# A change to a kernel

A Trainium2 kernel in raw Bass. Each change is traced through the code before it is run; then its result is given, and at the end why.

## The inputs

From the reference program:

~~~python
kernel_name = 'mk_adaln_d1_jaxref_r4_b4c9d0'
~~~

The reference program's inputs, by name, type and shape:

~~~text
L0_attn_x: float32 [1, 4096, 256]
L0_attn_Wq: float32 [256, 256]
L0_attn_bq: float32 [256]
L0_attn_Wk: float32 [256, 256]
L0_attn_bk: float32 [256]
L0_attn_Wv: float32 [256, 256]
L0_attn_bv: float32 [256]
L0_attn_Wo: float32 [256, 256]
L0_attn_bo: float32 [256]
L0_ffn_gate_w: float32 [256, 8]
L0_ffn_gate_b: float32 [8]
L0_ffn_W1: float32 [8, 256, 1024]
L0_ffn_b1: float32 [8, 1024]
L0_ffn_W2: float32 [8, 1024, 256]
L0_ffn_b2: float32 [8, 256]
L0_c: float32 [1, 256]
L0_wmod: float32 [256, 1536]
~~~

## The kernel

This version passes the check below. Parts that the changes do not touch are left out, as marked.

~~~python
from contextlib import ExitStack
import concourse.bass as bass
from concourse import mybir
ALU = mybir.AluOpType
ACT = mybir.ActivationFunctionType
AX = mybir.AxisListType
F32 = mybir.dt.float32
BF16 = mybir.dt.bfloat16
U32 = mybir.dt.uint32
I32 = mybir.dt.int32
P = 128
S = 4096
D = 256
KD = D // P
H = 16
HD = D // H
GH = 4
G = H // GH
NT = S // P
C = 512
NC = S // C
CB = C // P
# ... lines 23 to 25 left out
PARTS = 3 * HD
E = 8
# ... lines 28 to 33 stand in the diff
ROOM_UP = 70.0
ROOM_DOWN = 60.0
# ... lines 36 to 39 left out
def stack_runs(order, rows=STACK):
# ... lines 41 to 48 left out
def load_stack(eng, to, parts, order, heads, tokens, done, rows=STACK):
    for row, of, n in stack_runs(order, rows):
        eng.dma_start(to[row:row + n], parts[of:of + n, heads, tokens]).then_inc(done, 16)
class Tally:
    def __init__(self, sem, base=0):
        self.sem, self.base, self.n = sem, base, 0
    def inc(self, ins):
        self.n += 1
        return ins.then_inc(self.sem, 1)
    def wait(self, eng):
        eng.wait_ge(self.sem, self.base + self.n)
def attention_inputs(nc, dram, keep):
    with ExitStack() as ctx:
        def sb(name, shape, dt):
            return ctx.enter_context(nc.sbuf_tensor(name, shape, dt))
        def psum(name, shape, dt):
            return ctx.enter_context(nc.psum_tensor(name, shape, dt))
        def sem(name):
            return ctx.enter_context(nc.semaphore(name))
        ident, gates, v, mod_cols = keep["ident"], keep["gates"], keep["v"], keep["mod_cols"]
# ... lines 69 to 113 left out
        dve_step = sem("dve_step")
        act_step = sem("act_step")
        pool_step = sem("pool_step")
# ... lines 117 to 137 left out
        block = ctx.enter_context(nc.Block())
        @block.sync
        def _(sp):
# ... lines 141 to 145 left out
            sp.wait_ge(pool_step, 2)
            sp.dma_start(dram["k_parts"][PARTS:PARTS + 3].rearrange("r h s -> (r h) s"),
                         ones_rows[:]).then_inc(ones_stored, 16)
            with sp.Fori(0, NC // 2) as it:
                for u in range(2):
                    for n, (parts, name, kept) in enumerate(
# ... lines 152 to 154 left out
                        sp.dma_start(to.rearrange("(a d) h s -> (d h) a s", a=3 * KD),
                                     parts[:, u].rearrange("p a m s -> p (a m) s")).then_inc(kept[u], 16)
            sp.wait_ge(ones_stored, 16)
            for u in range(2):
                sp.wait_ge(k_stored[u], 16 * (NC // 2 + 1))
                sp.wait_ge(q_stored[u], 16 * (NC // 2 + 1))
        @block.gpsimd
        def _(pool):
            nc.gpsimd.memset(ones_rows[:], 1.0).then_inc(pool_step, 1)
            nc.gpsimd.memset(ones[:], 1.0).then_inc(pool_step, 1)
            pool.wait_ge(pool_step, 2)
            nc.gpsimd.affine_select(out=keep["ident"][:], in_=ones[:], compare_op=ALU.is_equal, fill=0.0,
                                    base=0, pattern=[[-1, P]], channel_multiplier=1).then_inc(pool_step, 1)
            nc.gpsimd.affine_select(out=keep["ident_bf"][:], in_=ones[:], compare_op=ALU.is_equal, fill=0.0,
                                    base=0, pattern=[[-1, P]], channel_multiplier=1).then_inc(pool_step, 1)
# ... lines 170 to 172 left out
            nc.gpsimd.affine_select(out=keep["mask_kq"][:], in_=keep["mask_kq"][:], compare_op=ALU.is_ge, fill=MASKED,
                                    base=0, pattern=[[1, P]], channel_multiplier=-1).then_inc(pool_step, 1)
            nc.gpsimd.affine_select(out=keep["mask_qk"][:], in_=keep["mask_qk"][:], compare_op=ALU.is_ge, fill=MASKED,
                                    base=0, pattern=[[-1, P]], channel_multiplier=1).then_inc(pool_step, 1)
# ... lines 177 to 183 left out
        def _(act):
# ... lines 185 to 233 left out
        def _(pe):
# ... lines 235 to 359 left out
def score_shifts(nc, dram, keep):
    with ExitStack() as ctx:
        def sb(name, shape, dt):
            return ctx.enter_context(nc.sbuf_tensor(name, shape, dt))
        def psum(name, shape, dt):
            return ctx.enter_context(nc.psum_tensor(name, shape, dt))
        def sem(name):
            return ctx.enter_context(nc.semaphore(name))
# ... lines 368 to 371 left out
        HH = H // KD
        RING = 4
# ... lines 374 to 397 left out
        pool_step = sem("sh_pool_step")
# ... lines 399 to 403 left out
        dve_step = sem("sh_dve_step")
# ... lines 405 to 410 left out
        stored = sem("sh_stored")
        block = ctx.enter_context(nc.Block())
# ... lines 413 to 419 left out
        def _(sp):
            load(sp, 1, "q_parts")
            load_stack(sp, keep["k_rows"][:, 0:GH * S].rearrange("r (h s) -> r h s", h=GH), dram["k_parts"], K_TERM,
                       slice(0, GH), slice(0, S), keep["k_in"])
            for part in range(3):
                sp.wait_ge(parts_ready, part + 1)
                to = dram["q_parts"][PARTS + part].rearrange("h (t s) -> (h t) s", s=P)
                sp.dma_start(to.rearrange("(n p) s -> p n s", p=P), parts[:, part]).then_inc(stored, 16)
            sp.wait_ge(stored, 16 * 3)
        @block.gpsimd
        def _(pool):
            nc.gpsimd.memset(own[:], 1.0).then_inc(pool_step, 1)
            nc.gpsimd.memset(ones[:], 1.0).then_inc(pool_step, 1)
            pool.wait_ge(pool_step, 1)
            nc.gpsimd.affine_select(out=own[:], in_=own[:], compare_op=ALU.is_ge, fill=0.0, base=0,
                                    pattern=[[-HD, HH]], channel_multiplier=1).then_inc(pool_step, 1)
            pool.wait_ge(pool_step, 3)
            nc.gpsimd.affine_select(out=own[:], in_=own[:], compare_op=ALU.is_ge, fill=0.0, base=HD - 1,
                                    pattern=[[HD, HH]], channel_multiplier=-1).then_inc(pool_step, 1)
        @block.scalar
        def _(act):
            load(act, 0, "k_parts")
            for part in range(TOKEN_PARTS):
                for n in range(2):
                    act.wait_ge(high_in[n][part], 16 * KD)
                    if part >= 2:
                        act.wait_ge(norms_ready, part - 1)
                    nc.scalar.activation(square[n][:, part % 2], high[n][:, :, part * W:(part + 1) * W],
                                         ACT.Square).then_inc(squared, 1)
            act.wait_ge(bound2_ready, 1)
            nc.scalar.activation(bound[:], bound2[:], ACT.Sqrt).then_inc(bound_ready, 1)
# ... lines 451 to 536 left out
def row_maxima(nc, dram, keep):
    with ExitStack() as ctx:
        def sb(name, shape, dt):
            return ctx.enter_context(nc.sbuf_tensor(name, shape, dt))
        def psum(name, shape, dt):
            return ctx.enter_context(nc.psum_tensor(name, shape, dt))
        def sem(name):
            return ctx.enter_context(nc.semaphore(name))
        ident, ident_bf, mask = keep["ident"], keep["ident_bf"], keep["mask_qk"]
        U = GH * CB
# ... lines 547 to 554 left out
        chunk = sb("mx_chunk", [P, U], F32)
# ... lines 556 to 566 left out
        stored = sem("mx_stored")
# ... lines 568 to 570 left out
        GROUP_UNITS = units_before(NC) - GH
# ... lines 572 to 574 left out
        block = ctx.enter_context(nc.Block())
        @block.sync
        def _(sp):
            sp.sem_inc(stored, 16)
            needed = sp.value_load(keep["too_wide"][0:1, 0:1], min_val=0, max_val=1)
            with sp.If(needed > 0):
                with sp.Fori(0, G) as g:
                    with sp.Fori(0, NC) as tile:
                        r = g * NC + tile
                        sp.wait_ge(turned, r + 1)
                        load_stack(sp, q_rows[:], dram["q_parts"], Q_TERM, bass.ds(g * GH, GH),
                                   bass.ds(tile * C, C), q_in, rows=ROWS)
                        load_stack(sp, k_rows[:], dram["k_parts"], K_TERM, bass.ds(g * GH, GH),
                                   slice(0, S), k_in, rows=ROWS)
                        sp.wait_ge(cut, r * CUT + CUT + 1)
                        for part in range(3):
                            to = dram["q_parts"][PARTS + part, bass.ds(g * GH, GH), bass.ds(tile * C, C)]
                            sp.dma_start(to.rearrange("h (j q) -> h j q", q=P), parts[:, part, :]).then_inc(stored, 16)
                        sp.wait_ge(stored, r * 48 + 64)
                        sp.sem_inc(written, 1)
# ... lines 595 to 692 left out
def attention(nc, dram, keep):
    with ExitStack() as ctx:
        def sb(name, shape, dt):
            return ctx.enter_context(nc.sbuf_tensor(name, shape, dt))
        def psum(name, shape, dt):
            return ctx.enter_context(nc.psum_tensor(name, shape, dt))
        def sem(name):
            return ctx.enter_context(nc.semaphore(name))
        ident, ident_bf, mask, v, mixed = (keep[n] for n in ("ident", "ident_bf", "mask_kq", "v", "mixed"))
        CT = 32
        RING = CB
# ... lines 704 to 738 left out
        block = ctx.enter_context(nc.Block())
        @block.sync
        def _(sp):
# ... lines 742 to 764 left out
        def _(pool):
# ... lines 766 to 771 left out
            with pool.Fori(0, G) as g:
                def copy(n, kb, slot):
                    pool.wait_ge(pv_done, n + 1)
                    pool.sem_inc(slot_free, 1)
# ... lines 776 to 789 left out
        def _(pe):
# ... lines 791 to 818 left out
            pe.sem_inc(turned, 1)
            pe.sem_inc(pv_done, LAG)
# ... lines 821 to 823 left out
            with pe.Fori(0, G) as g:
                def tile_steps(tile, last):
# ... lines 826 to 832 left out
                    waiting = [(0, RING - 1, False), (0, 0, False)]
                    for i, (j, first, slot) in enumerate(steps):
# ... lines 835 to 842 left out
                        waiting.append((first, slot, i == 0))
# ... lines 844 to 855 left out
        def _(act):
            nc.scalar.activation(warm[:], ident[:, 0:1], ACT.Exp).then_inc(exped, 1)
            act.sem_inc(exped, 3)
            with act.Fori(0, G) as g:
                def exponentials(n, first, slot):
                    for half in range(2):
# ... lines 862 to 865 left out
                        nc.scalar.activation(probs[:, slot, heads, first:C], ps_s[:, half, :, first:C],
                                             ACT.Exp).then_inc(exped, 1)
# ... lines 868 to 878 left out
        def _(dve):
            nc.vector.memset(probs[:, RING - 1], 0.0).then_inc(ready, 1)
            nc.vector.memset(out_T[:], 0.0).then_inc(out_read, 1)
            dve.sem_inc(normed, 2)
            with dve.Fori(0, G) as g:
                def tile_out(tile, last):
                    n = dve.snap(g * GROUP_STEPS + steps_before(tile))
                    r = g * NC + tile
                    dve.wait_ge(pv_done, n + tile * CB + (len(first_steps(last)) + 2 * LAG))
                    dve.wait_ge(turned, r + 2)
                    nc.vector.tensor_copy(out_T[:], ps_o[:]).then_inc(out_read, 1)
                    dve.wait_ge(turned, r + 3)
                    heads = ps_t[:].rearrange("p j (h c) -> p j h c", h=GH)
                    nc.vector.reciprocal(inv[:], heads[:, :, :, HD]).then_inc(inverted, 1)
                    dve.wait_ge(inverted, r + 1)
                    to = mixed[:, bass.ds(tile * CB, CB), bass.ds(g * (GH * HD), GH * HD)]
                    nc.vector.tensor_tensor(to.rearrange("p j (h d) -> p j h d", h=GH), heads[:, :, :, 0:HD],
                                            inv[:].unsqueeze(3).to_broadcast([P, CB, GH, HD]),
                                            ALU.mult).then_inc(normed, 1)
                over_tiles(dve, tile_out)
def route(nc, dram, keep):
    with ExitStack() as ctx:
        def sb(name, shape, dt):
            return ctx.enter_context(nc.sbuf_tensor(name, shape, dt))
        def psum(name, shape, dt):
            return ctx.enter_context(nc.psum_tensor(name, shape, dt))
# ... lines 905 to 911 stand in the diff
        gate_w = sb("rt_gate_w", [P, KD, E], F32)
# ... lines 913 to 928 left out
        top = [sb(f"rt_top_{i}", [P, CB], F32) for i in range(2)]
        least = sb("rt_least", [P, CB], F32)
        order = sb("rt_order", [P, E], F32)
        both = sb("rt_both", [P, CB, E], BF16)
# ... lines 933 to 950 stand in the diff
        run = [sb(f"rt_run_{i}", [P, E], F32) for i in range(2)]
# ... lines 952 to 961 stand in the diff
        ps_t = psum("rt_ps_t", [P, KD, C], F32)
# ... lines 963 to 966 left out
        pool_step = sem("rt_pool_step")
        dve_step = sem("rt_dve_step")
# ... lines 969 to 976 left out
        sum_ready = sem("rt_sum_ready")
# ... lines 978 to 982 left out
        h_kept = sem("rt_h_kept")
# ... lines 984 to 991 stand in the diff
        pick_step = sem("rt_pick_step")
# ... lines 993 to 999 left out
        block = ctx.enter_context(nc.Block())
        def pairs(eng, body, begin, end):
            with eng.Fori(begin, end) as it:
                for u in range(2):
                    body(it * 2 + u, u, it)
# ... lines 1005 to 1018 stand in the diff
                             ).then_inc(keep["weights_in"], 16)
            def load_w2(e):
                e = bass.ds(e, 1)
                sp.dma_start(keep["w2"][:, e].rearrange("p e f d -> p (e f) d"),
                             dram["W2"][e].rearrange("e (f p) d -> p (e f) d", p=P)
                             ).then_inc(keep["weights_in"], 16)
# ... lines 1025 to 1041 stand in the diff
                           allow_small_or_imprecise_dtypes=True).then_inc(pool_step, 1)
            nc.gpsimd.iota(starts_at[:], pattern=[[P, NT]], base=0, channel_multiplier=0,
                           allow_small_or_imprecise_dtypes=True).then_inc(pool_step, 1)
            nc.gpsimd.iota(queue_start[:], pattern=[[QROWS, E]], base=0, channel_multiplier=0,
                           allow_small_or_imprecise_dtypes=True).then_inc(pool_step, 1)
            nc.gpsimd.iota(queue_end[:], pattern=[[QROWS, E]], base=0, channel_multiplier=0,
                           allow_small_or_imprecise_dtypes=True).then_inc(pool_step, 1)
            nc.gpsimd.memset(zeros[:], 0.0).then_inc(pool_step, 1)
# ... lines 1050 to 1061 stand in the diff
                                        bo_gated[:].unsqueeze(1).to_broadcast([P, CB, D]),
                                        ALU.add).then_inc(x_biased, 1)
            def scatter(c, u):
                pool.wait_ge(rows_placed, c + 1)
                pool.sem_inc(may_scatter, 1)
                for j in range(CB):
                    for i in range(2):
                        pool.indirect_dma_start(
                            dram["queue"], bass.IndirectOffsetOnAxis(ap=row_int[:, u, j, i:i + 1], axis=0),
                            xs[:, u, j, :], None).then_inc(scattered[u], 16)
# ... lines 1072 to 1079 left out
            for u in range(2):
                pool.wait_ge(scattered[u], PAIRS * SCATTERS)
        @block.tensor
        def _(pe):
            pe.wait_ge(w_in, 16 * 5)
            nc.tensor.transpose(ps_t[:, 0, 0:E * FF], b1_rows[:], ident[0:E * FF, 0:E * FF]).then_inc(b1_turned, 1)
            pe.wait_ge(bias_ready, 1)
# ... lines 1087 to 1093 stand in the diff
                for k in range(KD):
                    for j in range(CB):
# ... lines 1096 to 1144 left out
        def _(act):
# ... lines 1146 to 1150 left out
                          ).then_inc(w_in, 16)
# ... lines 1152 to 1158 stand in the diff
            act.sem_inc(xs_ready, CB)
            act.wait_ge(dve_step, 1)
# ... lines 1161 to 1165 left out
            def normalise(c, u, it):
                act.wait_ge(var_ready, c + 1)
                nc.scalar.activation(std[:], mean_var[:, :, 1], ACT.Sqrt, bias=eps[:, 0:1]).then_inc(std_ready, 1)
                act.wait_ge(norm_ready, c + 1)
# ... lines 1170 to 1176 stand in the diff
                act.wait_ge(scored, c + 1)
# ... lines 1178 to 1186 left out
                chunk_steps(u, u, 0)
# ... lines 1188 to 1195 stand in the diff
            step = Tally(dve_step)
            step.inc(nc.vector.memset(eps[:], EPS))
            dve.sem_inc(sum_ready, 2)
            dve.sem_inc(o_read, 1)
            dve.sem_inc(score_kept, 1)
            dve.wait_ge(w_in, 16 * 5)
            STEPS = 2
            first = step.n
            def sum_chunk(c, u):
                step = Tally(dve_step, c * STEPS + first)
                dve.wait_ge(projected, c + 2)
                nc.vector.tensor_tensor(gated[:], ps_o[:], gates[:, 0, :].unsqueeze(1).to_broadcast([P, CB, D]),
                                        ALU.mult).then_inc(o_read, 1)
                dve.wait_ge(o_read, c + 2)
                dve.wait_ge(x_biased, c + 1)
                chunk = mixed[:, bass.ds(c * CB, CB), :]
                nc.vector.tensor_tensor(chunk, gated[:], x_now[:, u], ALU.add).then_inc(sum_ready, 1)
                dve.wait_ge(sum_ready, c + 3)
                dve.sem_inc(sum_seen, 1)
# ... lines 1215 to 1220 left out
                dve.sem_inc(stats_seen, 1)
# ... lines 1222 to 1227 left out
                nc.vector.scalar_tensor_tensor(out=shift[:], in0=mean_var[:, :, 0], scalar=-1.0, in1=rstd[:],
                                               op0=ALU.mult, op1=ALU.mult).then_inc(norm_ready, 1)
                assert step.n == STEPS
            def route_chunk(c, u):
                step = Tally(pick_step, c * PICK_STEPS)
                blocks = bass.ds(c * CB, CB)
# ... lines 1234 to 1237 left out
                nc.vector.tensor_tensor(score[:], ps_g[:, 0:CB * E].rearrange("p (j e) -> p j e", e=E),
                                        gate_b[:].unsqueeze(1).to_broadcast([P, CB, E]),
                                        ALU.add).then_inc(score_kept, 1)
                dve.wait_ge(score_kept, c + 2)
                values = score
                for i in range(2):
                    step.inc(nc.vector.tensor_reduce(top[i][:], values[:], AX.X, ALU.max))
                    step.wait(dve)
                    step.inc(nc.vector.tensor_tensor(equal[:], values[:], wide(top[i][:]), ALU.is_equal))
                    step.wait(dve)
                    step.inc(nc.vector.tensor_tensor(equal[:], equal[:], experts, ALU.mult))
                    step.wait(dve)
# ... lines 1250 to 1255 stand in the diff
                                                                in1=score[:], op0=ALU.mult, op1=ALU.add))
                        step.wait(dve)
# ... lines 1258 to 1264 stand in the diff
                step.wait(dve)
                nc.vector.tensor_tensor(queue_end[:], queue_end[:], ps_r[:, CB * E:(CB + 1) * E], ALU.add
                                        ).then_inc(count_read, 1)
                for i in range(2):
                    step.inc(nc.vector.tensor_tensor(equal[:], rank[:], pick[i][:, blocks], ALU.mult))
                    step.wait(dve)
# ... lines 1271 to 1294 stand in the diff
                                             starts_at[:].unsqueeze(1).to_broadcast([P, E, NT]), ALU.is_gt))
            step.wait(dve)
            step.inc(nc.vector.tensor_reduce(tiles[:], filled, AX.X, ALU.add))
            step.wait(dve)
            sums, n, reach = tiles, 0, 1
            while reach < E:
                to = run[n % 2]
                step.inc(nc.vector.tensor_copy(to[:, 0:reach], sums[:, 0:reach]))
                step.inc(nc.vector.tensor_tensor(to[:, reach:], sums[:, reach:], sums[:, 0:E - reach], ALU.add))
                step.wait(dve)
                sums, n, reach = to, n + 1, reach * 2
            step.inc(nc.vector.tensor_tensor(start[:], sums[:], tiles[:], ALU.subtract))
# ... lines 1307 to 1344 stand in the diff
        def sb(name, shape, dt):
            return ctx.enter_context(nc.sbuf_tensor(name, shape, dt))
        def psum(name, shape, dt):
            return ctx.enter_context(nc.psum_tensor(name, shape, dt))
        def sem(name):
            return ctx.enter_context(nc.semaphore(name))
# ... lines 1351 to 1357 stand in the diff
        y = sb("ex_y", [P, 2, D], F32)
# ... lines 1359 to 1361 left out
        ps_y = [psum(f"ex_ps_y_{u}", [P, C], F32) for u in range(2)]
# ... lines 1363 to 1368 left out
        h_turned = sem("ex_h_turned")
# ... lines 1370 to 1376 stand in the diff
                for u in range(2):
                    body(it * 2 + (u + 1), (u + 1) % 2, it)
        @block.sync
        def _(sp):
# ... lines 1381 to 1386 stand in the diff
            load(1, 1)
            for e in range(E - 3, E):
                sp.dma_start(w2[:, e], dram["W2"][e].rearrange("(f p) d -> p f d", p=P)).then_inc(w2_in, 16)
            load(2, 0)
# ... lines 1391 to 1405 stand in the diff
                pe.wait_ge(x_in[u], loads * 16)
                pe.wait_ge(xT_ready, tile + 1)
                for k in range(KD):
                    ins = nc.tensor.transpose(ps_x[:, k * P:(k + 1) * P], x_tile[:, u, k * P:(k + 1) * P], ident[:])
                ins.then_inc(x_turned, 1)
            def first_layer(tile):
                e = pe.value_load(owner[0:1, bass.ds(tile, 1)], min_val=0, max_val=E - 1)
# ... lines 1413 to 1428 left out
            def second_layer(tile, u):
                e = pe.value_load(owner[0:1, bass.ds(tile, 1)], min_val=0, max_val=E - 1)
                pe.wait_ge(rectified, tile * FF + 2 * FF)
                pe.wait_ge(y_ready, tile + 1)
# ... lines 1433 to 1437 left out
            pe.wait_ge(keep["weights_in"], 16 * (1 + NC + E - 3))
# ... lines 1439 to 1443 left out
            def tile_steps(tile, u, it):
                first_layer(tile)
                second_layer(tile - 1, 1 - u)
                turn_rows(tile + 1, 1 - u, it + 2)
                turn_hidden(tile)
            over_queue(pe, tile_steps)
            second_layer(TILES - 1, (TILES - 1) % 2)
        @block.scalar
        def _(act):
            act.sem_inc(h_copied[0], 1)
# ... lines 1454 to 1459 stand in the diff
                for f in range(FF):
                    nc.scalar.activation(hT[:, f, :], ps_hT[:, f, :], ACT.Relu,
                                         bias=b1[:, bass.ds(e * FF + f, 1)]).then_inc(rectified, 1)
            tile_steps(0)
            over_queue(act, lambda tile, u, it: tile_steps(tile))
        @block.vector
        def _(dve):
            dve.sem_inc(h_copied[1], 1)
            dve.sem_inc(xT_ready, 1)
            dve.sem_inc(y_ready, 2)
            def modulate(tile):
                dve.wait_ge(x_turned, tile + 3)
                for k in range(KD):
# ... lines 1473 to 1559 stand in the diff
        keep = {"weights_in": outer.enter_context(nc.semaphore("weights_in"))}
        kept(outer, "ident", [P, P], F32)
        kept(outer, "gates", [P, 2, D], F32)
        kept(outer, "mod_cols", [P, 8], F32)
        kept(outer, "mixed", [P, NT, D], F32)
        with ExitStack() as inner:
# ... lines 1566 to 1568 left out
            keep["k_in"] = inner.enter_context(nc.semaphore("k_in"))
# ... lines 1570 to 1572 left out
            kept(inner, "k_rows", [STACK, 2 * GH * S], BF16)
# ... lines 1574 to 1576 left out
        kept(outer, "w1", [P, E, KD, FF * P], F32)
# ... lines 1578 to 1590 stand in the diff
    "gate_w": "L0_ffn_gate_w", "gate_b": "L0_ffn_gate_b", "W1": "L0_ffn_W1", "b1": "L0_ffn_b1",
    "W2": "L0_ffn_W2", "b2": "L0_ffn_b2", "c": "L0_c", "wmod": "L0_wmod",
# ... lines 1593 to 1598 left out
    arrays, dram = {}, {}
# ... lines 1600 to 1602 left out
        dram[name] = nc.dram_tensor(f"in_{name}", a.shape, mybir.dt.from_np(a.dtype), kind="ExternalInput").ap()
# ... lines 1604 to 1606 left out
~~~

## The check

Each version is built for the chip and then run in the instruction-level simulator with its race detector on. The run must end, and the outputs must be finite and agree with the reference within bounds. A version can fail by a data race, a semaphore race, a deadlock, NaN or inf, wrong values, a read of memory that it has not written, or a refusal by the build. The simulator fills memory that was never written with NaN and refuses most reads of bytes that still belong to an earlier tile.

## Change 1, to the kernel above

~~~diff
--- before.py
+++ after.py
@@ -28,6 +28,8 @@
 FF = 1024 // P
 TILES = (2 * S + E * (P - 1)) // P
 QROWS = S + P
+WIDTH = D + 4
+TOKEN, APART, FIRST = D, D + 1, D + 2
 MASKED = -3.0e38
 EPS = 1e-5
 FIRST_KEYS = 32
@@ -905,7 +907,7 @@
         def sem(name):
             return ctx.enter_context(nc.semaphore(name))
         ident, gates, mod_cols, mixed = (keep[n] for n in ("ident", "gates", "mod_cols", "mixed"))
-        xs = keep["w2"][:, E - 3].rearrange("p (u j) d -> p u j d", u=2)
+        xs = sb("rt_xs", [P, 2, CB, WIDTH], F32)
         m_now = keep["w2"][:, E - 2].rearrange("p (u j) d -> p u j d", u=2)
         spare = keep["w2"][:, E - 1]
         wo = sb("rt_wo", [P, KD, D], F32)
@@ -933,18 +935,15 @@
         rank = sb("rt_rank", [P, CB, E], F32)
         row_now = sb("rt_row_now", [P, CB, 2], F32)
         row_int = sb("rt_row_int", [P, 2, CB, 2], U32)
-        *pick, moved = (spare[:, i].rearrange("p (t e) -> p t e", e=E) for i in range(3))
+        pick = [spare[:, i].rearrange("p (t e) -> p t e", e=E) for i in range(2)]
         filled = spare[:, 3].rearrange("p (e t) -> p e t", e=E)
-        row_of = sb("rt_row_of", [P, NT, 2], F32)
-        apart = sb("rt_apart", [P, NT], F32)
+        token = sb("rt_token", [P, NT], F32)
         before_bf = sb("rt_before", [P, P], BF16)
         ones_bf = sb("rt_ones", [P, P], BF16)
-        ex = sb("rt_ex", [P, NT], F32)
-        den = sb("rt_den", [P, NT], F32)
         queue_start = sb("rt_queue_start", [P, E], F32)
         queue_end = sb("rt_queue_end", [P, E], F32)
         end_int = sb("rt_end_int", [1, E], I32)
-        zeros = sb("rt_zeros", [P, D], F32)
+        zeros = sb("rt_zeros", [P, WIDTH], F32)
         starts_at = sb("rt_starts_at", [P, NT], F32)
         count = sb("rt_count", [P, E], F32)
         tiles = sb("rt_tiles", [P, E], F32)
@@ -952,10 +951,10 @@
         start = sb("rt_start", [P, E], F32)
         offset = sb("rt_offset", [P, E], F32)
         offset_step = sb("rt_offset_step", [1, E], F32)
-        shift_by = sb("rt_shift_by", [P, NT], F32)
-        tile_no = sb("rt_tile_no", [1, TILES + 1], F32)
-        begun = sb("rt_begun", [1, TILES + 1, E], F32)
-        owner = sb("rt_owner", [1, TILES + 1], F32)
+        tile_no = sb("rt_tile_no", [P, TILES + 1], F32)
+        begun = keep["w2"][:, E - 3].rearrange("p f d -> p (f d)")[:, 0:(TILES + 1) * E].rearrange(
+            "p (t e) -> p t e", e=E)
+        owner = sb("rt_owner", [P, TILES + 1], F32)
         row = sb("rt_row", [1, TILES + 1], F32)
         ps_a = psum("rt_ps_a", [P, KD, C], F32)
         ps_o = psum("rt_ps_o", [P, CB, D], F32)
@@ -984,8 +983,7 @@
         scored = sem("rt_scored")
         score_kept = sem("rt_score_kept")
         b1_turned = sem("rt_b1_turned")
-        tops_ready = sem("rt_tops_ready")
-        ex_ready = sem("rt_ex_ready")
+        x_stored = sem("rt_x_stored")
         both_ready = sem("rt_both_ready")
         counted = sem("rt_counted")
         count_read = sem("rt_count_read")
@@ -1005,14 +1003,20 @@
         PAIRS = NC // 2
         W1_SHARE = E // NC
         SCATTERS = CB * 2 * 16
+        sum_v = dram["sums"][0:S].rearrange("(t p) d -> p t d", p=P)
         @block.sync
         def _(sp):
+            def store_sum(c):
+                chunk = bass.ds(c * CB, CB)
+                sp.dma_start(sum_v[:, chunk, :], mixed[:, chunk, :]).then_inc(x_stored, 16)
             def load(c, u, it):
                 chunk = bass.ds(c * CB, CB)
                 sp.wait_ge(m_turned, c + 1)
                 sp.dma_start(m_now[:, u], mixed[:, chunk, :]).then_inc(m_in[u], 16)
                 sp.wait_ge(sum_ready, c + 1)
                 sp.dma_start(x_now[:, u], x_v[:, chunk, :]).then_inc(x_in[u], 16)
+                if not isinstance(it, int) or it > 0:
+                    store_sum(c - 2)
                 share = bass.ds(c * W1_SHARE, W1_SHARE)
                 sp.dma_start(keep["w1"][:, share].rearrange("p e k f -> p (e k) f"),
                              dram["W1"][share].rearrange("e (k p) f -> p (e k) f", p=P)
@@ -1025,17 +1029,25 @@
             def load_more(c, u, it):
                 load(c, u, it)
                 load_w2(c)
-            pairs(sp, load_more, 0, PAIRS // 2)
+            for u in range(2):
+                load_more(u, u, 0)
+            pairs(sp, load_more, 1, PAIRS // 2)
             pairs(sp, load, PAIRS // 2, PAIRS)
             sp.dma_start(keep["b2"][:], dram["b2"].rearrange("(a e) d -> a e d", a=1).partition_broadcast(P)
                          ).then_inc(keep["weights_in"], 16)
             for e in range(NC // 2, E - 3):
                 load_w2(e)
+            sp.wait_ge(pool_step, 5)
+            sp.dma_start(dram["sums"][S:S + P, :], zeros[:, 0:D]).then_inc(x_stored, 16)
             sp.wait_ge(ends_ready, 1)
             for e in range(E):
                 end = sp.value_load(end_int[0:1, e:e + 1], min_val=e * QROWS, max_val=e * QROWS + S)
                 sp.dma_start(dram["queue"][bass.ds(end, P), :], zeros[:]).then_inc(ends_cleared, 16)
+            for u in range(2):
+                sp.wait_ge(sum_ready, NC + u + 1)
+                store_sum(NC - 2 + u)
             sp.wait_ge(ends_cleared, 16 * E)
+            sp.wait_ge(x_stored, 16 * (NC + 1))
         @block.gpsimd
         def _(pool):
             nc.gpsimd.iota(order[:], pattern=[[1, E]], base=-E, channel_multiplier=0,
@@ -1050,12 +1062,16 @@
             nc.gpsimd.iota(tile_no[:], pattern=[[1, TILES + 1]], base=0, channel_multiplier=0,
                            allow_small_or_imprecise_dtypes=True).then_inc(pool_step, 1)
             nc.gpsimd.memset(ones_bf[:], 1.0).then_inc(pool_step, 1)
-            pool.wait_ge(pool_step, 7)
+            nc.gpsimd.iota(token[:], pattern=[[P, NT]], base=1, channel_multiplier=1,
+                           allow_small_or_imprecise_dtypes=True).then_inc(pool_step, 1)
+            nc.gpsimd.iota(keep["spill"][:], pattern=[[0, 1]], base=S + 1, channel_multiplier=1,
+                           allow_small_or_imprecise_dtypes=True).then_inc(pool_step, 1)
+            pool.wait_ge(pool_step, 9)
             nc.gpsimd.affine_select(out=before_bf[:], in_=ones_bf[:], compare_op=ALU.is_gt, fill=0.0, base=0,
                                     pattern=[[1, P]], channel_multiplier=-1).then_inc(pool_step, 1)
             pool.wait_ge(w_in, 16 * 5)
             nc.gpsimd.tensor_tensor(bo_gated[:], bo_gated[:], gates[:, 0, :], ALU.mult).then_inc(pool_step, 1)
-            pool.wait_ge(pool_step, 9)
+            pool.wait_ge(pool_step, 11)
             def add_bias(c, u, it):
                 pool.wait_ge(x_in[u], it * 16 + 16)
                 nc.gpsimd.tensor_tensor(x_now[:, u], x_now[:, u],
@@ -1087,7 +1103,7 @@
             pe.sem_inc(m_turned, 2)
             pe.sem_inc(projected, 1)
             pe.sem_inc(scored, 1)
-            pe.wait_ge(pool_step, 9)
+            pe.wait_ge(pool_step, 11)
             def project(c, u, it):
                 pe.wait_ge(m_in[u], it * 16 + 16)
                 pe.wait_ge(a_kept, c + 1)
@@ -1152,7 +1168,7 @@
             act.dma_start(b1_rows[:], dram["b1"].rearrange("e (f p) -> (e f) p", p=P)).then_inc(w_in, 16)
             act.wait_ge(b1_turned, 1)
             nc.scalar.copy(keep["b1"][:], ps_t[:, 0, 0:E * FF]).then_inc(bias_ready, 1)
-            act.wait_ge(pool_step, 9)
+            act.wait_ge(pool_step, 11)
             act.sem_inc(a_kept, 1)
             act.wait_ge(bias_ready, 1)
             act.sem_inc(h_kept, 1)
@@ -1170,7 +1186,7 @@
                 if not isinstance(it, int) or it > 0:
                     act.wait_ge(scattered[u], it * SCATTERS)
                 for j in range(CB):
-                    nc.scalar.activation(xs[:, u, j, :], mixed[:, bass.ds(c * CB + j, 1), :].rearrange("p a d -> p (a d)"),
+                    nc.scalar.activation(xs[:, u, j, 0:D], mixed[:, bass.ds(c * CB + j, 1), :].rearrange("p a d -> p (a d)"),
                                          ACT.Identity, scale=rstd[:, j:j + 1],
                                          bias=shift[:, j:j + 1]).then_inc(xs_ready, 1)
                 act.wait_ge(x_turned, c + 1)
@@ -1188,8 +1204,6 @@
             pairs(act, chunk_steps, 1, PAIRS - 1)
             chunk_steps(NC - 2, 0, PAIRS - 1)
             normalise(NC - 1, 1, PAIRS - 1)
-            act.wait_ge(tops_ready, 1)
-            nc.scalar.activation(ex[:], apart[:], ACT.Exp).then_inc(ex_ready, 1)
             act.wait_ge(h_kept, NC + 1)
         @block.vector
         def _(dve):
@@ -1250,6 +1264,8 @@
                     step.inc(nc.vector.tensor_reduce(least[:], equal[:], AX.X, ALU.min))
                     step.wait(dve)
                     step.inc(nc.vector.tensor_tensor(pick[i][:, blocks], experts, wide(least[:]), ALU.is_equal))
+                    if i == 0:
+                        step.inc(nc.vector.tensor_copy(xs[:, u, :, FIRST], least[:]))
                     step.wait(dve)
                     if i == 0:
                         step.inc(nc.vector.scalar_tensor_tensor(out=masked[:], in0=pick[0][:, blocks], scalar=MASKED,
@@ -1258,7 +1274,8 @@
                         values = masked
                 nc.vector.tensor_tensor(both[:], pick[0][:, blocks], pick[1][:, blocks], ALU.add
                                         ).then_inc(both_ready, 1)
-                step.inc(nc.vector.tensor_tensor(apart[:, blocks], top[1][:], top[0][:], ALU.subtract))
+                step.inc(nc.vector.tensor_tensor(xs[:, u, :, APART], top[1][:], top[0][:], ALU.subtract))
+                step.inc(nc.vector.tensor_copy(xs[:, u, :, TOKEN], token[:, blocks]))
                 dve.wait_ge(counted, c + 1)
                 step.inc(nc.vector.tensor_tensor(rank[:], ps_r[:, 0:CB * E].rearrange("p (j e) -> p j e", e=E),
                                                  queue_end[:].unsqueeze(1).to_broadcast([P, CB, E]), ALU.add))
@@ -1271,24 +1288,21 @@
                     step.inc(nc.vector.tensor_reduce(row_now[:, :, i], equal[:], AX.X, ALU.add))
                     step.wait(dve)
                 nc.vector.tensor_copy(row_int[:, u], row_now[:]).then_inc(rows_placed, 1)
-                step.inc(nc.vector.tensor_scalar(row_of[:, blocks, :], row_now[:], 1.0, None, ALU.mult))
-                step.wait(dve)
                 dve.wait_ge(rows_placed, c + 1)
                 dve.wait_ge(count_read, c + 2)
                 assert step.n == PICK_STEPS
             def chunk_steps(c, u, it):
                 sum_chunk(c, u)
                 route_chunk(c - 1, 1 - u)
-            PICK_STEPS = 18
+            PICK_STEPS = 19
             dve.sem_inc(count_read, 1)
-            dve.wait_ge(pool_step, 9)
+            dve.wait_ge(pool_step, 11)
             sum_chunk(0, 0)
             chunk_steps(1, 1, 0)
             pairs(dve, chunk_steps, 1, PAIRS)
             route_chunk(NC - 1, 1)
             step = Tally(dve_step, first + NC * STEPS)
             nc.vector.tensor_copy(end_int[:], queue_end[0:1, :]).then_inc(ends_ready, 1)
-            dve.sem_inc(tops_ready, 1)
             step.inc(nc.vector.tensor_tensor(count[:], queue_end[:], queue_start[:], ALU.subtract))
             step.wait(dve)
             step.inc(nc.vector.tensor_tensor(filled, count[:].unsqueeze(2).to_broadcast([P, E, NT]),
@@ -1307,38 +1321,24 @@
             step.wait(dve)
             step.inc(nc.vector.scalar_tensor_tensor(out=offset[:], in0=start[:], scalar=float(P), in1=queue_start[:],
                                                     op0=ALU.mult, op1=ALU.subtract))
-            step.inc(nc.vector.tensor_tensor(begun[:], tile_no[:].unsqueeze(2).to_broadcast([1, TILES + 1, E]),
-                                             start[0:1, :].unsqueeze(1).to_broadcast([1, TILES + 1, E]), ALU.is_ge))
-            step.wait(dve)
-            step.inc(nc.vector.tensor_reduce(owner[:], begun[:], AX.X, ALU.add))
+            step.inc(nc.vector.tensor_tensor(begun, tile_no[:].unsqueeze(2).to_broadcast([P, TILES + 1, E]),
+                                             start[:].unsqueeze(1).to_broadcast([P, TILES + 1, E]), ALU.is_ge))
+            step.wait(dve)
+            step.inc(nc.vector.tensor_reduce(owner[:], begun, AX.X, ALU.add))
             step.inc(nc.vector.tensor_copy(offset_step[:, 0:1], offset[0:1, 0:1]))
             step.inc(nc.vector.tensor_tensor(offset_step[:, 1:], offset[0:1, 1:], offset[0:1, 0:E - 1], ALU.subtract))
             step.wait(dve)
-            step.inc(nc.vector.tensor_scalar(keep["owner"][:], owner[:], -1.0, None, ALU.add))
-            step.inc(nc.vector.tensor_tensor(begun[:], begun[:],
+            step.inc(nc.vector.tensor_scalar(keep["owner"][:], owner[0:1, :], -1.0, None, ALU.add))
+            step.inc(nc.vector.tensor_scalar(keep["owner_of"][:], owner[:], -1.0 - E, None, ALU.add))
+            step.inc(nc.vector.tensor_tensor(begun[0:1], begun[0:1],
                                              offset_step[:].unsqueeze(1).to_broadcast([1, TILES + 1, E]), ALU.mult))
             step.wait(dve)
-            step.inc(nc.vector.tensor_reduce(row[:], begun[:], AX.X, ALU.add))
-            step.wait(dve)
-            step.inc(nc.vector.scalar_tensor_tensor(out=row[:], in0=tile_no[:], scalar=float(P), in1=row[:],
+            step.inc(nc.vector.tensor_reduce(row[:], begun[0:1], AX.X, ALU.add))
+            step.wait(dve)
+            step.inc(nc.vector.scalar_tensor_tensor(out=row[:], in0=tile_no[0:1, :], scalar=float(P), in1=row[:],
                                                     op0=ALU.mult, op1=ALU.subtract))
             step.wait(dve)
             step.inc(nc.vector.tensor_scalar(keep["row_of_tile"][:], row[:], queue_end[0:1, E - 1:E], None, ALU.min))
-            for i in range(2):
-                step.inc(nc.vector.tensor_tensor(moved, pick[i], offset[:].unsqueeze(1).to_broadcast([P, NT, E]),
-                                                 ALU.mult))
-                step.wait(dve)
-                step.inc(nc.vector.tensor_reduce(shift_by[:], moved, AX.X, ALU.add))
-                step.wait(dve)
-                step.inc(nc.vector.tensor_tensor(row_of[:, :, i], row_of[:, :, i], shift_by[:], ALU.add))
-                step.wait(dve)
-            step.inc(nc.vector.tensor_copy(keep["slots"][:], row_of[:].rearrange("p t i -> p (t i)")))
-            dve.wait_ge(ex_ready, 1)
-            step.inc(nc.vector.tensor_scalar_add(den[:], ex[:], 1.0))
-            step.wait(dve)
-            step.inc(nc.vector.reciprocal(keep["share"][:, 0, :], den[:]))
-            step.wait(dve)
-            step.inc(nc.vector.tensor_tensor(keep["share"][:, 1, :], ex[:], keep["share"][:, 0, :], ALU.mult))
             step.wait(dve)
 def experts(nc, dram, keep):
     with ExitStack() as ctx:
@@ -1351,7 +1351,15 @@
         ident, mod_cols, w1, w2, b1, b2, owner = (
             keep[n] for n in ("ident", "mod_cols", "w1", "w2", "b1", "b2", "owner"))
         HALVES = FF * P // C
-        x_tile = sb("ex_x_tile", [P, 2, D], F32)
+        gates, owner_of, spill = keep["gates"], keep["owner_of"], keep["spill"]
+        x_tile = sb("ex_x_tile", [P, 2, WIDTH], F32)
+        sign = sb("ex_sign", [P, 1], F32)
+        padding = sb("ex_padding", [P, 1], F32)
+        lead = sb("ex_lead", [P, TILES], F32)
+        grown = sb("ex_grown", [P, TILES], F32)
+        den = sb("ex_den", [P, 1], F32)
+        share = sb("ex_share", [P, 1], F32)
+        answer_to = sb("ex_answer_to", [P, TILES], U32)
         xT = sb("ex_xT", [P, KD, P], F32)
         h = sb("ex_h", [P, FF * P], F32)
         hT = sb("ex_hT", [P, FF, P], F32)
@@ -1370,7 +1378,12 @@
         rectified = sem("ex_rectified")
         out_done = sem("ex_out_done")
         y_ready = sem("ex_y_ready")
-        y_stored = [sem(f"ex_y_stored_{u}") for u in range(2)]
+        y_added = sem("ex_y_added")
+        meta_step = sem("ex_meta_step")
+        meta_read = sem("ex_meta_read")
+        grown_ready = sem("ex_grown_ready")
+        share_step = sem("ex_share_step")
+        out_stored = sem("ex_out_stored")
         block = ctx.enter_context(nc.Block())
         def over_queue(eng, body, done=0):
             with eng.Fori(done, (TILES - 1) // 2) as it:
@@ -1381,6 +1394,8 @@
             sp.sem_inc(x_turned, 2)
             def load(tile, u):
                 sp.wait_ge(x_turned, tile + 1)
+                if not isinstance(tile, int) or tile >= 2:
+                    sp.wait_ge(meta_read, tile - 1)
                 row = sp.value_load(keep["row_of_tile"][0:1, bass.ds(tile, 1)], min_val=0, max_val=E * QROWS - P)
                 sp.dma_start(x_tile[:, u, :], dram["queue"][bass.ds(row, P), :]).then_inc(x_in[u], 16)
             load(0, 0)
@@ -1391,15 +1406,20 @@
             over_queue(sp, lambda tile, u, it: load(tile, u), done=1)
             load(TILES, TILES % 2)
             sp.wait_ge(x_in[TILES % 2], 16 * ((TILES + 1) // 2))
+            sp.wait_ge(y_added, 16 * TILES)
+            sp.dma_start(dram["out"].rearrange("a (p t) d -> p (a t d)", p=P),
+                         dram["sums"][0:S].rearrange("(p t) d -> p (t d)", p=P)).then_inc(out_stored, 16)
+            sp.wait_ge(out_stored, 16)
         @block.gpsimd
         def _(pool):
-            def store(tile, u):
+            for tile in range(TILES):
                 pool.wait_ge(y_ready, tile + 3)
-                pool.dma_start(dram["answers"][bass.ds(tile * P, P), :], y[:, u, :]).then_inc(y_stored[u], 16)
-            store(0, 0)
-            over_queue(pool, lambda tile, u, it: store(tile, u))
-            for u in range(2):
-                pool.wait_ge(y_stored[u], 16 * ((TILES + 1 - u) // 2))
+                if tile > 0:
+                    pool.wait_ge(y_added, 16 * tile)
+                pool.indirect_dma_start(dram["sums"],
+                                        bass.IndirectOffsetOnAxis(ap=answer_to[:, tile:tile + 1], axis=0),
+                                        y[:, tile % 2, :], None, compute_op=ALU.add).then_inc(y_added, 16)
+            pool.wait_ge(y_added, 16 * TILES)
         @block.tensor
         def _(pe):
             def turn_rows(tile, u, loads):
@@ -1454,6 +1474,9 @@
             act.sem_inc(rectified, FF)
             def tile_steps(tile):
                 e = act.value_load(owner[0:1, bass.ds(tile, 1)], min_val=0, max_val=E - 1)
+                act.wait_ge(meta_read, tile + 1)
+                nc.scalar.activation(grown[:, bass.ds(tile, 1)], lead[:, bass.ds(tile, 1)],
+                                     ACT.Exp).then_inc(grown_ready, 1)
                 act.wait_ge(hidden[0], tile + 1)
                 nc.scalar.copy(h[:, 0:C], ps_h[0][:]).then_inc(h_copied[0], 1)
                 act.wait_ge(h_turned, tile + 1)
@@ -1473,87 +1496,66 @@
                     ins = nc.vector.tensor_scalar(xT[:, k, :], ps_x[:, k * P:(k + 1) * P], mod_cols[:, 6 + k:7 + k],
                                                   mod_cols[:, 4 + k:5 + k], ALU.mult, ALU.add)
                 ins.then_inc(xT_ready, 1)
+            META = 3
+            def read_meta(tile, u):
+                step = Tally(meta_step, tile * META)
+                row = x_tile[:, u, :]
+                step.inc(nc.vector.tensor_scalar(sign[:], row[:, FIRST:FIRST + 1], owner_of[:, bass.ds(tile, 1)], 2.0,
+                                                 ALU.is_equal, ALU.mult))
+                step.inc(nc.vector.tensor_scalar(padding[:], row[:, TOKEN:TOKEN + 1], 0.0, spill[:, 0:1],
+                                                 ALU.is_equal, ALU.mult))
+                step.wait(dve)
+                step.inc(nc.vector.scalar_tensor_tensor(out=lead[:, bass.ds(tile, 1)], in0=sign[:], scalar=-1.0,
+                                                        in1=row[:, APART:APART + 1], op0=ALU.add, op1=ALU.mult))
+                nc.vector.scalar_tensor_tensor(out=answer_to[:, bass.ds(tile, 1)], in0=padding[:], scalar=-1.0,
+                                               in1=row[:, TOKEN:TOKEN + 1], op0=ALU.add,
+                                               op1=ALU.add).then_inc(meta_read, 1)
+                dve.wait_ge(meta_read, tile + 1)
+                assert step.n == META
             def copy_hidden(tile):
                 dve.wait_ge(hidden[1], tile + 1)
                 nc.vector.tensor_copy(h[:, C:2 * C], ps_h[1][:]).then_inc(h_copied[1], 1)
-            def answer(tile, u, stores):
+            SHARE = 3
+            def answer(tile, u):
                 e = dve.value_load(owner[0:1, bass.ds(tile, 1)], min_val=0, max_val=E - 1)
+                step = Tally(share_step, tile * SHARE)
+                dve.wait_ge(grown_ready, tile + 1)
+                step.inc(nc.vector.tensor_scalar_add(den[:], grown[:, bass.ds(tile, 1)], 1.0))
+                step.wait(dve)
+                step.inc(nc.vector.reciprocal(share[:], den[:]))
                 dve.wait_ge(out_done, tile + 1)
-                if not isinstance(stores, int) or stores > 0:
-                    dve.wait_ge(y_stored[u], stores * 16)
-                nc.vector.tensor_tensor(y[:, u, :], ps_y[u][:, 0:D],
-                                        b2[:, bass.ds(e, 1), :].rearrange("p a d -> p (a d)"),
-                                        ALU.add).then_inc(y_ready, 1)
+                if not isinstance(tile, int) or tile >= 2:
+                    dve.wait_ge(y_added, tile * 16 - 16)
+                step.inc(nc.vector.tensor_tensor(y[:, u, :], ps_y[u][:, 0:D],
+                                                 b2[:, bass.ds(e, 1), :].rearrange("p a d -> p (a d)"), ALU.add))
+                step.wait(dve)
+                nc.vector.scalar_tensor_tensor(out=y[:, u, :], in0=y[:, u, :], scalar=share[:, 0:1],
+                                               in1=gates[:, 1, :], op0=ALU.mult, op1=ALU.mult).then_inc(y_ready, 1)
+                assert step.n == SHARE
             modulate(0)
+            read_meta(0, 0)
             copy_hidden(0)
             modulate(1)
+            read_meta(1, 1)
             def tile_steps(tile, u, it):
                 copy_hidden(tile)
-                answer(tile - 1, 1 - u, it)
+                answer(tile - 1, 1 - u)
                 modulate(tile + 1)
+                if not isinstance(tile, int) or tile + 1 < TILES:
+                    read_meta(tile + 1, 1 - u)
             for tile in (1, 2):
                 tile_steps(tile, tile % 2, 0)
-            over_queue(dve, tile_steps, done=1)
-            answer(TILES - 1, (TILES - 1) % 2, (TILES - 1) // 2)
-def combine(nc, dram, keep):
-    with ExitStack() as ctx:
-        def sb(name, shape, dt):
-            return ctx.enter_context(nc.sbuf_tensor(name, shape, dt))
-        def sem(name):
-            return ctx.enter_context(nc.semaphore(name))
-        RING = 8
-        share, gates, mixed = keep["share"], keep["gates"], keep["mixed"]
-        answer = [sb(f"co_answer_{i}", [P, RING, D], F32) for i in range(2)]
-        fetched = [sem(f"co_fetched_{r}") for r in range(RING)]
-        stored = [sem(f"co_stored_{r}") for r in range(RING)]
-        dve_step = sem("co_dve_step")
-        summed = sem("co_summed")
-        out_v = dram["out"].rearrange("a (t p) d -> p (a t) d", p=P)
-        block = ctx.enter_context(nc.Block())
-        @block.gpsimd
-        def _(pool):
-            for t in range(NT):
-                if t >= RING:
-                    pool.wait_ge(stored[t % RING], 16 * (t // RING))
-                for i in range(2):
-                    pool.indirect_dma_start(answer[i][:, t % RING, :], None, dram["answers"],
-                                            bass.IndirectOffsetOnAxis(ap=keep["slots"][:, 2 * t + i:2 * t + i + 1],
-                                                                      axis=0)).then_inc(fetched[t % RING], 16)
-        @block.sync
-        def _(sp):
-            with sp.Fori(0, NT // RING) as it:
-                for r in range(RING):
-                    sp.wait_ge(summed, it * RING + (r + 1))
-                    sp.dma_start(out_v[:, bass.ds(it * RING + r, 1), :], answer[1][:, r:r + 1, :]
-                                 ).then_inc(stored[r], 16)
-            for r in range(RING):
-                sp.wait_ge(stored[r], 16 * (NT // RING))
-        @block.vector
-        def _(dve):
-            STEPS = 3
-            with dve.Fori(0, NT // RING) as it:
-                for r in range(RING):
-                    t = it * RING + r
-                    step = Tally(dve_step, t * STEPS)
-                    dve.wait_ge(fetched[r], it * 32 + 32)
-                    first, second = answer[0][:, r, :], answer[1][:, r, :]
-                    step.inc(nc.vector.tensor_scalar(first, first, share[:, 0, bass.ds(t, 1)], None, ALU.mult))
-                    step.wait(dve)
-                    step.inc(nc.vector.scalar_tensor_tensor(out=second, in0=second,
-                                                            scalar=share[:, 1, bass.ds(t, 1)], in1=first,
-                                                            op0=ALU.mult, op1=ALU.add))
-                    step.wait(dve)
-                    step.inc(nc.vector.tensor_tensor(second, second, gates[:, 1, :], ALU.mult))
-                    step.wait(dve)
-                    nc.vector.tensor_tensor(second, second,
-                                            mixed[:, bass.ds(t, 1), :].rearrange("p a d -> p (a d)"),
-                                            ALU.add).then_inc(summed, 1)
-                    assert step.n == STEPS
+            with dve.Fori(1, (TILES - 1) // 2 - 1) as it:
+                for u in range(2):
+                    tile_steps(it * 2 + (u + 1), (u + 1) % 2, it)
+            for tile in (TILES - 2, TILES - 1):
+                tile_steps(tile, tile % 2, 0)
+            answer(TILES - 1, (TILES - 1) % 2)
 def adaln_attention_experts(nc, dram):
     for name in ("k_parts", "q_parts"):
         dram[name] = nc.dram_tensor(name, (PARTS + STACK - ROWS, H, S), BF16).ap()
-    for name, rows in (("queue", E * QROWS), ("answers", TILES * P)):
-        dram[name] = nc.dram_tensor(name, (rows, D), F32).ap()
+    dram["queue"] = nc.dram_tensor("queue", (E * QROWS, WIDTH), F32).ap()
+    dram["sums"] = nc.dram_tensor("sums", (S + P, D), F32).ap()
     with ExitStack() as outer:
         def kept(ctx, name, shape, dt):
             keep[name] = ctx.enter_context(nc.sbuf_tensor("kept_" + name, shape, dt))
@@ -1578,13 +1580,12 @@
         kept(outer, "w2", [P, E, FF, D], F32)
         kept(outer, "b1", [P, E * FF], F32)
         kept(outer, "b2", [P, E, D], F32)
-        kept(outer, "slots", [P, 2 * NT], U32)
-        kept(outer, "share", [P, 2, NT], F32)
+        kept(outer, "owner_of", [P, TILES + 1], F32)
+        kept(outer, "spill", [P, 1], F32)
         kept(outer, "owner", [1, TILES + 1], I32)
         kept(outer, "row_of_tile", [1, TILES + 1], I32)
         route(nc, dram, keep)
         experts(nc, dram, keep)
-        combine(nc, dram, keep)
 INPUTS = {
     "x": "L0_attn_x", "Wq": "L0_attn_Wq", "bq": "L0_attn_bq", "Wk": "L0_attn_Wk", "bk": "L0_attn_bk",
     "Wv": "L0_attn_Wv", "bv": "L0_attn_bv", "Wo": "L0_attn_Wo", "bo": "L0_attn_bo",
~~~

### Trace

1. The hunks in order.
   - Constants: WIDTH=260, TOKEN=256, APART=257, FIRST=258.
   - route buffers: `xs` leaves `w2[:, E-3]` for its own [P,2,CB,260]; `begun` moves into `w2[:, E-3]`; `row_of`, `apart`, `ex`, `den`, `shift_by` go; `token` arrives; `tile_no` and `owner` grow to P partitions.
   - Semaphores: `tops_ready` and `ex_ready` go, `x_stored` arrives.
   - sp: stores of `mixed` to `sums`, plus zeros for the spill rows.
   - pool: two iotas; counts 7→9 and 9→11.
   - act: writes `xs[..., 0:D]`; the Exp leaves.
   - dve: writes columns FIRST, APART, TOKEN; PICK_STEPS 18→19; the tail is rewritten.
   - experts: metadata per tile, shares, scatter-add into `sums`, copy to `out`. combine is removed.

2. Pool counts. Before the first wait stand order, starts_at, queue_start, queue_end, zeros, tile_no, ones_bf: seven. With token and spill, nine. affine_select makes ten and bo_gated eleven. All four waits for 9 (pool, pe, act, dve) become 11. sp waits `pool_step` ≥ 5 for `zeros`, the fifth increment. Can a value of 5 be reached without the memset? The increments come from one queue, but the Trainium skill says the eight Q7 cores drift between instructions while an instruction completes only when all cores signal. ScalarE, VectorE and GpSimd queues are strict FIFO, so five completions are the first five. Besides, sp reaches this line after its loops, whose m_turned waits need pe past 11. Closed.

3. PICK_STEPS. Old: per i the loop holds five steps for reduce, equal, mult, reduce (least), pick, plus masked for i=0. That is 5+6=11; apart 1, rank 1, a hidden step or so, then per i mult and reduce 4, and row_of 1: 18. The listed sum is 11+1+1+4+1=18, with none hidden, since `rank` is followed only by a wait. New: +1 FIRST, +1 TOKEN, −1 row_of = 19. The assertion holds.

4. xs columns against the scatter. xs[:, u] is written by dve in route_chunk(c) at FIRST, APART, TOKEN. The previous scatter from that slot is chunk c−2; act waits `scattered[u] >= it * SCATTERS` before its write. Does dve inherit that? route_chunk(c) waits on `scored` or its kin in left-out lines before reading ps_g; ps_g for chunk c comes from pe using act's hT-like copies, made at the end of normalise(c). In act, normalise(c) contains the scattered wait, then xs, then `act.wait_ge(x_turned, c + 1)`, which needs pe to transpose xs of chunk c. Scores of chunk c are a product of those transposes, and dve adds ps_g. So dve's writes are behind act's wait through pe. Whether a race detector follows this: act wait → act writes → xs_ready → pe → scored → dve. Closed.

5. scatter source visibility. Pool waits `rows_placed >= c+1`, incremented by the copy to row_int. APART and TOKEN steps come earlier; after them the step.wait after row mult covers all prior step increments since Tally counts all, and `step.wait(dve)` occurs before the row_int copy. So all three columns are complete. act's D columns are behind x_turned and scores. Column 259 of xs is never written, yet the scatter sends `xs[:, u, j, :]` with all 260 columns.

6. Question: does column 259 count as a read of unwritten memory? rt_xs is a fresh SBUF tensor and FIRST = D+2 = 258. Every write into xs is 0:256, 258, 257, 256. No memset of xs appears in the hunks, and all changed lines are in the diff, so no unseen line writes the new column. The scatter reads 4 bytes per partition per row that no line in route writes. SBUF bytes at that address may hold earlier blocks' data, since the allocator reuses space from attention's ExitStack. The simulator fills never-written memory with NaN; whether stale bytes of an ended raw tensor are refused is stated for bytes that belong to an earlier tile. A copy of NaN through DMA to DRAM `queue`, then into x_tile column 259, is not consumed: read_meta reads only FIRST, TOKEN and APART, and turn_rows only 0..255. So no NaN reaches an output; the risk is a refusal of the read itself by the DMA. This stays open.

7. queue rows beyond the written ones. Old code clears P rows from each end with zeros; the new zeros are 260 wide. Tiles start at row_of_tile, and the last rows fall in the cleared 128. Scatter and clear write disjoint rows: the end is past all scattered rows. Row index min with queue_end[E−1] keeps surplus tiles inside cleared rows, so TOKEN=0 there.

8. Deadlock in sp route. load(c) first trips are peeled with it=0 ints; `load_more(u,u,0)` runs c=0,1. Then pairs from 1 gives c=2.., store_sum(c−2) after `sum_ready >= c+1`. sum_ready has a base of 2 plus one per chunk, so c+1 means c−1 sums finished: chunks 0..c−2. Correct. At the tail: NC+u+1 = 9 → 7 chunks done → store 6; 10 → store 7. x_stored: 8 stores plus the spill = NC+1 = 9. PAIRS//2=2, so c=2,3 then 4..7. Closed. mixed is not overwritten after the sum.

9. Token map. `sum_v` uses (t p), so row = t·128+p; token = 128t+p+1, row+1. Then answer_to = TOKEN−1 for real rows. For padding: TOKEN=0, padding = spill = S+1+p; −1+0 gives S+p. Within S+128. The old output view was (t p) too; the final copy is linear. x_v's left-out layout is matched by the old out_v.
   
10. FIRST values. order is iota base −E: expert e is e−8. `least` = e−8 or 0's minimum, so FIRST = e−8. owner counts starts ≤ tile, so e+1; owner_of = e+1−9 = e−8. Equality holds. sign = 2 if first; lead = (2−1)·(t1−t0) = t1−t0 for the first: share = 1/(1+exp(t1−t0)), the top one. For the second, +(t0−t1): 1/(1+exp(t0−t1)). Correct. Padding gives lead 0.

11. `begun` in w2[:, E−3]: TILES = (8192+1016)//128 = 71; 72·8 = 576 ≤ 2048. W2 for E−3 is loaded in experts after the block. route's load_w2 stops at E−4. `pick` and `filled` in spare stay. begun's in-place multiply on partition 0 follows owner's read by a wait. The write of owner_of reads owner after a wait. `queue_end[0:1, E−1:E]` scalar is unchanged.

12. experts. sp load waits meta_read ≥ tile−1: tile−2 read. read_meta(tile+1) sits in DVE's tile_steps(tile); load(73−…): load(TILES=71) waits meta_read ≥ 70, modulate(71) runs in tile 70. Loop: done=1 peeled (1,2); Fori(1,34) gives tiles 3..68; then 69, 70. At 70 read_meta is skipped. meta_read total 71.
    act: meta_read ≥ tile+1 before hidden. dve gives read_meta(t+1) in step t, before copy_hidden(t+1). modulate(t+1) needs turn_rows(t+1), after pe's second_layer(t−1), whose y_ready ≥ t: base 2 plus answers. answer(t−1) needs out_done, y_added (t−2 finished), grown t−1. No cycle: act's tile t relu follows meta_read(t), made in dve step t−1.
    y slots: y_added ≥ 16(tile−1) means tiles up to tile−2 landed. Pool waits `y_ready >= tile+3`, i.e. answer(tile) and its predecessors, as y_ready starts at 2. Adds are serial, as the accumulate warning demands. answer_to is ordered by meta_read then y_ready. share is reused: answer(t+1) overwrites share while the previous final op may still read it; y_ready is awaited by neither dve line directly, but out_done(t+1) follows pe's y_ready wait (t+1 → ≥ t+2, answers to t−1). Den and reciprocal(t+1) precede out_done; yet copy_hidden, modulate and read_meta stand between, with `dve.wait_ge(meta_read)` on a later DVE instruction in the FIFO, whose completion follows. For tile 70 the neighbours are copy_hidden(70), answer(69), modulate(71), then answer(70): modulate waits x_turned 74, i.e. turn_rows(71), which pe issues after second_layer(69).

13. At that last trip, does anything order reciprocal(70) after the y op of answer(69)? The wait on `share_step` for den(70) is a later DVE completion in the strict FIFO, and step.wait follows den(70) before the reciprocal is not printed as missing: `step.wait(dve)` stands there. den(70) completes after the answer(69) op. Closed.

14. Weighing. The arithmetic, counts and orders close. The riskiest new access is the scatter of column 259 of `xs`, never written under that name; the values go nowhere, but a check on reads of unwritten memory could stop there. The region was lived in by earlier blocks, and the stated rule fills unwritten bytes with NaN rather than refusing a raw read, so the forecast leans to a pass, with `x_tile` columns read only at 0..258 as the closing lines.

Verdict before the run: it passes the check (chance of passing: 62 in 100).

### Result

The version read memory that it had not written, or went out of bounds.

~~~text
RuntimeError: Attempt to read data for sbuf tensor rt_xs (id: 95) accessed memory that's potentially conflicting with
  - sh_square_q (line 365, 
~~~

## Trying a fix

Step 6 found it: the scatter's read of column 259 of `rt_xs` is the likely refused read, in bytes the cut message ties to `sh_square_q` (its line 365). Three metadata columns exist, so `WIDTH = D + 4` is one too wide; at `D + 3` every sent column is written.

~~~diff
--- before.py
+++ after.py
@@ -29,5 +29,5 @@
 TILES = (2 * S + E * (P - 1)) // P
 QROWS = S + P
-WIDTH = D + 4
+WIDTH = D + 3
 TOKEN, APART, FIRST = D, D + 1, D + 2
 MASKED = -3.0e38
~~~

Rows become 259 wide and columns 0 to 258 are all written before `rows_placed` lets the scatter start. `xs`, `zeros`, `queue` and `x_tile` share WIDTH, so shapes still agree and space shrinks; no semaphore count moves. A row of 1036 bytes stays aligned to fp32. The remaining risk is a later fault in the new expert steps or the accumulating scatter, which this early refusal kept from running. Chance of passing: 80 in 100.

The patched version passed the check.

The pass confirms that the 260th column was the only thing the check refused: no later fault showed in the expert steps or the accumulating scatter. It does not show which instruction made the refused read. That columns 0 to 255 are written before `rows_placed` lets the scatter start rests partly on left-out lines of the tensor engine's block, which the patch does not touch. The patched version was not run on a chip. The patch cures the read, adds no order and keeps the whole change. Another place to mend is `xs` itself: a memset of its last column ordered before the first scatter, at the cost of one more instruction.

## Why change 1 failed

The check refuses most reads of memory that the version has not written, whether or not the value is used. Here column 259 of `rt_xs` has no writer, and the message says that the bytes read may conflict with `sh_square_q`, a tensor of the earlier block `score_shifts`. Before the change, `xs` rows were D wide and the activation wrote all of `xs[:, u, j, :]`, so the scatter sent nothing unwritten.

On a chip (not run) only stale bytes would travel to `queue` and `x_tile`; by the printed code no output depends on them.

The trace in hindsight. Step 5 found the place and counted it correctly. Step 6 left the question open, and step 14 then decided it wrongly: "the stated rule fills unwritten bytes with NaN rather than refusing a raw read". That distinction was assumed. The check lists "a read of memory that it has not written" as a failure in itself, and nothing in it exempts a raw tensor or a value that nobody consumes. With `WIDTH`, `FIRST` and the writers printed, this pointed to a refused read before the run.

Step 3 reaches 18 and 19 correctly, but its "a hidden step or so" is needless: 11 + 1 + 1 + 4 + 1 is already 18. In step 12 "load(73−…)" refers to nothing; the last load is `load(TILES, TILES % 2)`, tile 71.

To carry over. When a change widens a row that a DMA sends, add up the columns written and compare them with the columns a DMA sends: under this check a padding column that nobody uses still counts as a read.
